# A change to a kernel

A Trainium2 kernel in Tile for eight cores. Each change is traced through the code before it is run; then its result is given, and at the end why.

## The inputs

From the reference program:

~~~python
kernel_name = 'mk_seq_postln_d1_jaxref_r4_8d1ddb'
~~~

The reference program's inputs, by name, type and shape, before any split over the cores:

~~~text
L0_attn_x: bfloat16 [4, 1024, 512]
L0_attn_Wq: bfloat16 [512, 1024]
L0_attn_Wk: bfloat16 [512, 256]
L0_attn_Wv: bfloat16 [512, 256]
L0_attn_Wo: bfloat16 [1024, 512]
L0_attn_lambda_q1: bfloat16 [32]
L0_attn_lambda_k1: bfloat16 [32]
L0_attn_lambda_q2: bfloat16 [32]
L0_attn_lambda_k2: bfloat16 [32]
L0_attn_gn_w: bfloat16 [1024]
L0_attn_gn_b: bfloat16 [1024]
L0_ffn_W_up: bfloat16 [2048, 512]
L0_ffn_W_gate: bfloat16 [2048, 512]
L0_ffn_W_down: bfloat16 [512, 2048]
~~~

## The kernel

This version passes the check below.

~~~python
import math
import ml_dtypes
import numpy as np
import concourse.bass as bass
import concourse.tile as tile
from concourse import mybir
BF = mybir.dt.bfloat16
F32 = mybir.dt.float32
I32 = mybir.dt.int32
ACT = mybir.ActivationFunctionType
ALU = mybir.AluOpType
AX = mybir.AxisListType
ENG = mybir.EngineType
GROUP = [list(range(8))]
T = 1024
SCALE = 1.0 / math.sqrt(32.0)
RL_LO = 1e-30
RL_HI = 1e20
def input_shard_spec():
    j = ("core_b", "hbm")
    r = ("core_a", "core_b", "hbm")
    return {
        "L0_attn_Wq": (None, j),
        "L0_attn_Wk": (None, j),
        "L0_attn_Wv": (None, j),
        "L0_attn_gn_w": (j,),
        "L0_attn_gn_b": (j,),
        "L0_ffn_W_up": (r, None),
        "L0_ffn_W_gate": (r, None),
        "L0_ffn_W_down": (None, r),
    }
def _tables():
    d = np.arange(128) % 32
    inv = 1.0 / 10000.0 ** ((d // 2) * 2 / 32.0)
    ang = inv[:, None] * np.arange(T)[None, :]
    cossin = np.concatenate([np.cos(ang), np.sin(ang)], axis=1)
    rot = np.zeros((128, 128), np.float32)
    for p in range(0, 128, 2):
        rot[p + 1, p] = -1.0
        rot[p, p + 1] = 1.0
    ident = np.eye(128, dtype=np.float32)
    blk = np.kron(np.eye(2), np.ones((64, 64))).astype(np.float32) / 64.0
    bf = ml_dtypes.bfloat16
    return cossin.astype(bf), np.concatenate([rot, ident], axis=1).astype(bf), blk
class Slots:
    def tile(self, *a, **k):
        return self.pool.tile(*a, **k)
class Two:
    def __init__(self, pool):
        self.pool, self.order, self.held = pool, ["m0", "m1"], set()
        self.used, self.step = {}, 0
    def free(self):
        for t in self.order:
            if t not in self.held:
                return t, self.used.get(t) == self.step
        return None, True
    def tile(self, shape, dtype, tag=None, name=None, hold=False):
        t, _ = self.free()
        self.order.remove(t)
        self.order.append(t)
        self.used[t] = self.step
        if hold:
            self.held.add(t)
        tile = self.pool.tile(shape, dtype, tag=t, name=name)
        self.last = t
        return tile
    def close(self, t):
        self.held.discard(t)
        self.used[t] = self.step
def kernel(tc, ins, outs):
    nc = tc.nc
    x = ins["L0_attn_x"]
    out = outs[0]
    cossin_np, rotid_np, blk_np = _tables()
    cs_d = nc.inline_tensor(cossin_np, name="cs_tab")
    ri_d = nc.inline_tensor(rotid_np, name="ri_tab")
    bo_d = nc.inline_tensor(blk_np, name="bo_tab")
    with (
        tc.tile_pool(name="const", bufs=1) as cp,
        tc.tile_pool(name="big", bufs=5) as bp,
        tc.tile_pool(name="work", bufs=2) as wp,
        tc.tile_pool(name="psM", bufs=1, space=bass.MemoryType.PSUM) as psM_,
        tc.manual_schedule(engines={ENG.PE, ENG.Activation, ENG.Pool, ENG.DVE}),
    ):
        pid = nc.sync.partition_id()
        psS = Slots()
        psM = Two(psM_)
        xt = [bp.tile([128, 8, 512], BF, tag="big", name=f"x{b}") for b in range(2)]
        xsrc = [x[bass.ds((pid // 4) * 2 + b, 1), :, :].rearrange("o (n p) d -> p (o n) d", p=128) for b in range(2)]
        cs_src = cs_d[:, :].rearrange("p (c t) -> p c t", c=2)
        rotid = cp.tile([128, 256], BF, name="rotid")
        rot = rotid[:, 0:128]
        ident = rotid[:, 128:256]
        wk1 = cp.tile([128, 4, 64], BF, name="wk1")
        wq = cp.tile([128, 4, 256], BF, name="wq")
        wv = cp.tile([128, 4, 64], BF, name="wv")
        cs = cp.tile([128, 2, T], BF, name="cs")
        wnat = bp.tile([128, 4, 1024], BF, tag="big", name="wnat")
        wu_n = wnat[:, 0, :].rearrange("p (n d) -> p n d", n=2)
        wg_n = wnat[:, 1, :].rearrange("p (n d) -> p n d", n=2)
        wd_n = wnat[:, 2, :].rearrange("p (n d) -> p n d", n=4)
        lam4 = cp.tile([128, 4, 32], BF, name="lam4")
        gnwb = cp.tile([128, 2, 2], BF, name="gnwb")
        bones = cp.tile([128, 128], F32, name="bones")
        wo = cp.tile([128, 8, 512], BF, name="wo")
        xres = cp.tile([128, 4, 512], BF, name="xres")
        nc.scalar.dma_start(out=rotid[:], in_=ri_d[:, :])
        nc.scalar.dma_start(out=wk1[:], in_=ins["L0_attn_Wk"][:, :].rearrange("(k p) f -> p k f", p=128))
        nc.scalar.dma_start(out=wq[:], in_=ins["L0_attn_Wq"][:, :].rearrange("(k p) f -> p k f", p=128))
        def load_x(b, n0):
            for n in range(n0, n0 + 4, 2):
                nc.sync.dma_start(out=xt[b][:, n : n + 2, :], in_=xsrc[b][:, n : n + 2, :])
        load_x(0, 0)
        nc.sync.dma_start(out=cs[:, :, 0:512], in_=cs_src[:, :, 0:512])
        nc.sync.dma_start(out=wv[:], in_=ins["L0_attn_Wv"][:, :].rearrange("(k p) f -> p k f", p=128))
        load_x(0, 4)
        nc.sync.dma_start(out=cs[:, :, 512:T], in_=cs_src[:, :, 512:T])
        for n, k in enumerate(("q1", "k1", "q2", "k2")):
            nc.sync.dma_start(out=lam4[:, n, :], in_=ins["L0_attn_lambda_" + k][None, :].to_broadcast([128, 32]))
        nc.sync.dma_start(out=wu_n, in_=ins["L0_ffn_W_up"][:, :].rearrange("(n p) d -> p n d", p=128))
        nc.sync.dma_start(out=wg_n, in_=ins["L0_ffn_W_gate"][:, :].rearrange("(n p) d -> p n d", p=128))
        nc.sync.dma_start(out=wd_n, in_=ins["L0_ffn_W_down"][:, :].rearrange("(n p) e -> p n e", p=128))
        load_x(1, 0)
        load_x(1, 4)
        nc.sync.dma_start(out=gnwb[:, 0, :], in_=ins["L0_attn_gn_w"][:].rearrange("(b p) -> p b", p=128))
        nc.sync.dma_start(out=gnwb[:, 1, :], in_=ins["L0_attn_gn_b"][:].rearrange("(b p) -> p b", p=128))
        nc.sync.dma_start(out=bones[:], in_=bo_d[:, :])
        nc.sync.dma_start(out=wo[:], in_=ins["L0_attn_Wo"][:, :].rearrange("(k p) d -> p k d", p=128))
        nc.sync.dma_start(out=xres[:], in_=x[:, bass.ds(pid * 128, 128), :].rearrange("b p d -> p b d"))
        warm = cp.tile([128, 512], BF, name="warm")
        nc.vector.memset(warm[:], 0.0)
        vaug = [cp.tile([128, 8, 65], BF, name=f"va{b}") for b in range(2)]
        neghalf = cp.tile([128, 2], F32, name="neghalf")
        nc.gpsimd.memset(neghalf[:], -0.5)
        for b in range(2):
            nc.gpsimd.memset(vaug[b][:, :, 64:65], 1.0)
        onesf = cp.tile([128, 128], F32, name="onesf")
        nc.gpsimd.memset(onesf[:], 1.0 / (2048 * 512))
        tri = cp.tile([128, 128], BF, name="tri")
        nc.gpsimd.memset(tri[:], 1.0)
        nc.gpsimd.affine_select(out=tri[:], in_=tri[:], pattern=[[1, 128]], compare_op=ALU.is_ge, fill=0.0, base=0, channel_multiplier=-1)
        one1 = cp.tile([128, 1], F32, name="one1")
        nc.gpsimd.memset(one1[:], 1.0)
        wk = cp.tile([128, 4, 2, 64], BF, name="wk")
        for c in range(2):
            nc.vector.tensor_copy(out=wk[:, :, c, :], in_=wk1[:])
        qk = [cp.tile([128, 3, T], BF, name=f"qr{b}") for b in range(2)]
        class Project:
            def __init__(self, b):
                self.b = b
                self.xT = bp.tile([128, 4, T], BF, tag="big", name=f"xT{b}")
                self.state = {}
            def xpose(self, n, act=False):
                b = self.b
                pt = psM.tile([128, 2, 4, 128], BF, tag="m", name=f"pt{b}_{n}")
                for a in range(2):
                    for k in range(4):
                        nc.tensor.transpose(pt[:, a, k, :], xt[b][:, n + a, k * 128 : (k + 1) * 128], ident)
                dst = self.xT[:, :, n * 128 : (n + 2) * 128].rearrange("p k (a c) -> p a k c", a=2)
                if act:
                    nc.scalar.copy(out=dst, in_=pt[:])
                else:
                    nc.vector.tensor_copy(out=dst, in_=pt[:])
            def proj(self, h, blk, dense=False):
                b = self.b
                if dense:
                    pp = psS.tile([128, 2, 512], F32, tag="S", name=f"pp{b}{h}{blk}")
                    dst, rdst = pp[:, 0, :], pp[:, 1, :]
                else:
                    pp = psM.tile([128, 512], F32, tag="m", name=f"pp{b}{h}{blk}")
                    dst, rdst = pp[:], None
                for k in range(4):
                    w = wk[:, k, :, :] if blk == 2 else wq[:, k, blk * 128 : (blk + 1) * 128]
                    nc.tensor.matmul(dst, lhsT=w, rhs=self.xT[:, k, h * 512 : (h + 1) * 512], start=(k == 0), stop=(k == 3))
                def evac():
                    qs = wp.tile([128, 512], BF, tag="qs", bufs=3, name=f"qs{b}{h}{blk}")
                    nc.scalar.copy(out=qs[:], in_=dst)
                    t1 = wp.tile([128, 512], BF, tag="t1", name=f"t1{b}{h}{blk}")
                    eng = nc.vector if dense else nc.gpsimd
                    eng.tensor_tensor(out=t1[:], in0=qs[:], in1=cs[:, 0, h * 512 : h * 512 + 512], op=ALU.mult)
                    self.state[h, blk] = (qs, t1, rdst)
                if dense:
                    evac()
                else:
                    return evac
            def rope(self, h, blk):
                b, qr = self.b, qk[self.b]
                qs, t1, pr = self.state.pop((h, blk))
                if pr is None:
                    prt = psM.tile([128, 512], F32, tag="m", name=f"pr{b}{h}{blk}")
                    pr = prt[:]
                nc.tensor.matmul(pr, lhsT=rot, rhs=qs[:], start=True, stop=True)
                t2 = wp.tile([128, 512], BF, tag="t2", name=f"t2{b}{h}{blk}")
                nc.vector.tensor_tensor(out=t2[:], in0=pr, in1=cs[:, 1, h * 512 : h * 512 + 512], op=ALU.mult)
                nc.vector.tensor_tensor(out=qr[:, blk, h * 512 : (h + 1) * 512], in0=t1[:], in1=t2[:], op=ALU.add)
            def vproj(self, h):
                b = self.b
                pv = psM.tile([128, 4, 64], F32, tag="m", name=f"pv{b}{h}")
                for n in range(4):
                    for k in range(4):
                        nc.tensor.matmul(pv[:, n, :], lhsT=self.xT[:, k, (4 * h + n) * 128 : (4 * h + n + 1) * 128], rhs=wv[:, k, :], start=(n == 0 and k == 0), stop=(k == 3), skip_group_check=True)
                nc.vector.tensor_copy(out=vaug[b][:, 4 * h : 4 * h + 4, 0:64], in_=pv[:])
            def half_dense(self, h):
                self.xpose(4 * h)
                self.xpose(4 * h + 2, act=True)
                self.proj(h, 2, True)
                self.proj(h, 0, True)
                self.rope(h, 2)
                self.proj(h, 1, True)
                self.rope(h, 0)
                self.vproj(h)
                self.rope(h, 1)
            def dense(self):
                self.xpose(0)
                self.xpose(2, act=True)
                self.proj(0, 2, True)
                self.proj(0, 0, True)
                self.rope(0, 2)
                self.xpose(4)
                self.proj(0, 1, True)
                self.rope(0, 0)
                self.xpose(6, act=True)
                self.vproj(0)
                self.rope(0, 1)
                self.proj(1, 2, True)
                self.proj(1, 0, True)
                self.rope(1, 2)
                if self.b == 0:
                    ternary_abs(0)
                self.proj(1, 1, True)
                self.rope(1, 0)
                if self.b == 0:
                    ternary_abs(1)
                self.vproj(1)
                self.rope(1, 1)
                if self.b == 0:
                    ternary_abs(2)
            def half_units(self, h):
                u = [lambda n=n: self.xpose(4 * h + 2 * n) for n in range(2)]
                u.append(lambda: self.proj(h, 2))
                u.append(lambda: self.vproj(h))
                u.append(lambda: self.rope(h, 2))
                u.append(lambda: self.proj(h, 0))
                u.append(lambda: self.rope(h, 0))
                u.append(lambda: self.proj(h, 1))
                u.append(lambda: self.rope(h, 1))
                return u
        W = {}
        W["part"] = cp.tile([128, 3], F32, name="wpart")
        def ternary_abs(n):
            nc.scalar.activation(out=wnat[:, 3, :], in_=wnat[:, n, :], func=ACT.Abs, accum_out=W["part"][:, n : n + 1])
        def ternary_gather():
            allp = cp.tile([128, 8, 3], F32, name="allp")
            with tc.collective(replica_groups=GROUP, shared_outs=[allp[:]], sems=1) as cc:
                (s0,) = cc.sems
                inc = cc.remote_dma_broadcast_einops(allp[:], W["part"][:], remote_sem=s0, repeat="R p f -> S p R f")
                cc.wait_inc(s0, inc, acquire=[allp[:]])
            W["allp"] = allp
        def ternary_scale():
            tot = cp.tile([128, 3], F32, name="wtot")
            nc.vector.tensor_reduce(out=tot[:], in_=W["allp"][:].rearrange("p r f -> p f r"), axis=AX.X, op=ALU.add)
            pw = psM.tile([128, 512], F32, tag="m", name="pw")
            nc.tensor.matmul(pw[:, 0:3], lhsT=onesf[:], rhs=tot[:], start=True, stop=True)
            sc = cp.tile([128, 3], F32, name="wsc")
            nc.vector.tensor_scalar(out=sc[:], in0=pw[:, 0:3], scalar1=1e-8, scalar2=None, op0=ALU.add)
            th = cp.tile([128, 2, 3], F32, name="wth")
            nc.vector.tensor_scalar(out=th[:, 0, :], in0=sc[:], scalar1=0.5, scalar2=None, op0=ALU.mult)
            nc.vector.tensor_scalar(out=th[:, 1, :], in0=sc[:], scalar1=-0.5, scalar2=None, op0=ALU.mult)
            ssum = cp.tile([128, 1], F32, name="ssum")
            nc.vector.tensor_tensor(out=ssum[:], in0=sc[:, 1:2], in1=sc[:, 2:3], op=ALU.mult)
            nc.vector.tensor_tensor(out=ssum[:], in0=ssum[:], in1=th[:, 0, 0:1], op=ALU.mult)
            W["th"], W["ssum"] = th, ssum
            W["wsend"] = bp.tile([128, 3072], BF, tag="big", name="wsend")
        def ternary_quant(n, half):
            sl = slice(half * 512, half * 512 + 512)
            w, c, th = wnat[:, n, sl], wnat[:, 3, sl], W["th"]
            nc.vector.tensor_scalar(out=c, in0=w, scalar1=th[:, 0, n : n + 1], scalar2=None, op0=ALU.is_gt)
            nc.vector.tensor_scalar(out=w, in0=w, scalar1=th[:, 1, n : n + 1], scalar2=-1.0, op0=ALU.is_ge, op1=ALU.add)
            nc.gpsimd.tensor_tensor(out=w, in0=w, in1=c, op=ALU.add)
        def ternary_pose(n):
            tq = wnat[:, n, :]
            na, nb = (2, 4) if n < 2 else (4, 2)
            ws = W["wsend"][:, n * 1024 : (n + 1) * 1024].rearrange("p (k a c) -> p a k c", k=nb, a=na)
            pt = psM.tile([128, na, nb, 128], BF, tag="m", name=f"wtp{n}")
            for i in range(na):
                for k in range(nb):
                    s = (i * nb + k) * 128
                    nc.tensor.transpose(pt[:, i, k, :], tq[:, s : s + 128], ident)
            nc.vector.tensor_copy(out=ws, in_=pt[:])
        def ternary_send():
            wall = cp.tile([128, 8, 3072], BF, name="wall")
            with tc.collective(replica_groups=GROUP, shared_outs=[wall[:]], sems=1) as cc:
                (s0,) = cc.sems
                inc = cc.remote_dma_broadcast_einops(wall[:], W["wsend"][:], remote_sem=s0, repeat="R p f -> S p R f")
                cc.wait_inc(s0, inc, acquire=[wall[:]])
            W["wall"] = wall
        OTs = [bp.tile([128, 2, T], BF, tag="OT", bufs=2, name=f"OT{b}") for b in range(2)]
        bst = [cp.tile([128, 2, 4, 6], F32, name=f"bst{b}") for b in range(2)]
        rls = [cp.tile([128, 16, 4], F32, name=f"rl{b}") for b in range(2)]
        Os = {}
        late = []
        seen = [set(), set()]
        quads = []
        for b in range(2):
            for i in range(7, 3, -1):
                for blk in range(2):
                    for ii in (i, 7 - i):
                        quads += [(b, ii, blk, j) for j in range(ii + 1)]
        quartets = [quads[n : n + 4] for n in range(0, len(quads), 4)]
        NS = len(quads) // 3
        HALF = NS // 2
        LAG = 2
        Stile, etile, accs = {}, {}, {}
        def scores(u):
            S = psS.tile([128, 3, 4, 128], F32, tag="S", name=f"S{u}")
            for q in range(4):
                for s in range(3):
                    k, rg = divmod(3 * u + s, 4)
                    b, i, blk, j = quartets[k][q]
                    qr = qk[b]
                    ps = slice(rg * 32, rg * 32 + 32)
                    nc.tensor.matmul(
                        S[:, s, q, :],
                        lhsT=qr[ps, 2, j * 128 : (j + 1) * 128],
                        rhs=qr[ps, blk, i * 128 : (i + 1) * 128],
                        start=True, stop=True, skip_group_check=True,
                    )
            Stile[u] = S
        post = []
        def flush():
            while post:
                post.pop(0)()
        def exps(u):
            e = wp.tile([128, 3, 4, 128], BF, tag="e", bufs=6, name=f"e{u}")
            nc.scalar.activation(out=e[:].rearrange("p s q t -> p (s q t)"), in_=Stile.pop(u)[:].rearrange("p s q t -> p (s q t)"), func=ACT.Exp, scale=SCALE)
            flush()
            etile[u] = e
        def mask(u):
            for k in range(3 * u // 4, (3 * u + 2) // 4 + 1):
                s0, s1 = max(4 * k - 3 * u, 0), min(4 * k + 4 - 3 * u, 3)
                for q, (b, i, blk, j) in enumerate(quartets[k]):
                    if j == i:
                        dg = etile[u][:, s0:s1, q, :]
                        nc.vector.tensor_tensor(out=dg, in0=dg, in1=tri[:, None, :].to_broadcast([128, s1 - s0, 128]), op=ALU.mult)
        def av(n, step):
            k, q = divmod(n, 4)
            b, i, blk, j = quartets[k][q]
            if j == 0:
                t, busy = psM.free()
                if t is None or (busy and ready(n) >= step - LAG):
                    return False
                accs[b, i, blk] = psM.tile([128, 4, 65], F32, hold=True, name=f"acc{b}{i}{blk}"), psM.last
            acc, t = accs[b, i, blk]
            for m in range(4):
                u, s = divmod(4 * k + m, 3)
                nc.tensor.matmul(
                    acc[:, m, :], lhsT=etile[u][:, s, q, :], rhs=vaug[b][:, j, :],
                    start=(j == 0 and m == 0), stop=(j == i), skip_group_check=True,
                )
            if j == i:
                psM.close(t)
                finish_block(b, i, blk, acc)
                if blk == 1:
                    late.append((step + 2, b, lambda: transpose_O(b, i)))
            return True
        def ready(n):
            return (4 * (n // 4) + 3) // 3
        def finish_block(b, i, blk, acc):
            if blk == 0:
                Os[b, i] = wp.tile([128, 2, 128], BF, tag="O", bufs=4, name=f"O{b}{i}")
            O = Os[b, i]
            rl = rls[b][:, 2 * i + blk, :]
            ac = wp.tile([128, 4, 65], F32, tag="ac", bufs=4, name=f"ac{b}{i}{blk}")
            nc.vector.tensor_copy(out=ac[:], in_=acc[:])
            nc.vector.reciprocal(out=rl, in_=ac[:, :, 64])
            cf = wp.tile([128, 4], F32, tag="cf", bufs=4, name=f"cf{b}{i}{blk}")
            nc.vector.tensor_tensor(out=cf[:], in0=rl, in1=lamrow[:], op=ALU.mult)
            nrm = wp.tile([128, 2, 2, 64], F32, tag="nrm", bufs=3, name=f"nrm{b}{i}{blk}")
            nc.gpsimd.tensor_tensor(out=nrm[:].rearrange("p a m f -> p (a m) f"), in0=ac[:, :, 0:64], in1=cf[:, :, None].to_broadcast([128, 4, 64]), op=ALU.mult)
            nc.gpsimd.tensor_tensor(out=O[:, blk, :].rearrange("p (a f) -> p a f", a=2), in0=nrm[:, :, 0, :], in1=nrm[:, :, 1, :], op=ALU.add)
        def transpose_O(b, i):
            O, OT = Os.pop((b, i)), OTs[b]
            po = psM.tile([128, 2, 128], BF, tag="m", name=f"po{b}{i}")
            for blk in range(2):
                nc.tensor.transpose(po[:, blk, :], O[:, blk, :], ident)
            nc.vector.tensor_copy(out=OT[:, :, i * 128 : (i + 1) * 128], in_=po[:])
            seen[b].add(i)
            q = i // 2
            if 2 * q in seen[b] and 2 * q + 1 in seen[b]:
                for blk in range(2):
                    nc.vector.bn_stats(out=bst[b][:, blk, q, :], in_=OT[:, blk, q * 256 : (q + 1) * 256])
        def guard_check(b):
            ext = cp.tile([128, 2], F32, name=f"ext{b}")
            flat = rls[b][:].rearrange("p a m -> p (a m)")
            nc.vector.tensor_reduce(out=ext[:, 0:1], in_=flat, axis=AX.X, op=ALU.min)
            nc.vector.tensor_reduce(out=ext[:, 1:2], in_=flat, axis=AX.X, op=ALU.max)
            tot = cp.tile([128, 1], F32, name=f"rsum{b}")
            nc.vector.tensor_reduce(out=tot[:], in_=flat, axis=AX.X, op=ALU.add)
            bad = cp.tile([128, 1], F32, name=f"bad{b}")
            nc.vector.tensor_scalar(out=bad[:], in0=ext[:, 0:1], scalar1=RL_LO, scalar2=None, op0=ALU.is_ge)
            nc.vector.scalar_tensor_tensor(out=bad[:], in0=ext[:, 1:2], scalar=RL_HI, in1=bad[:], op0=ALU.is_le, op1=ALU.mult)
            nc.vector.scalar_tensor_tensor(out=bad[:], in0=tot[:], scalar=64 * RL_HI, in1=bad[:], op0=ALU.is_le, op1=ALU.mult)
            nc.vector.tensor_scalar(out=bad[:], in0=bad[:], scalar1=-1.0, scalar2=1.0, op0=ALU.mult, op1=ALU.add)
            W["bad", b] = bad
        def guard_flag(b):
            bad = W["bad", b]
            pb = psM.tile([1, 1], F32, tag="m", name=f"pb{b}")
            nc.tensor.matmul(pb[:], lhsT=bad[:], rhs=one1[:], start=True, stop=True)
            flag = cp.tile([1, 1], I32, name=f"flag{b}")
            nc.vector.tensor_copy(out=flag[:], in_=pb[:])
            W["flag", b] = flag
        def guard(b):
            flag = W["flag", b]
            rv = nc.values_load(flag[0:1, 0:1], skip_runtime_bounds_check_because="only compared with zero")
            with tc.If(rv > 0):
                exact_attention(b)
        def exact_attention(b):
            qr, va, OT = qk[b], vaug[b], OTs[b]
            qflat = qr[:].rearrange("p c t -> p (c t)")
            OTflat = OT[:].rearrange("p c t -> p (c t)")
            sx = bp.tile([128, T], F32, tag="big", name=f"xs{b}")
            xe = bp.tile([128, 2, T], BF, tag="big", name=f"xe{b}")
            msk = bp.tile([128, 2 * T], F32, tag="big", name=f"xk{b}")
            mx = wp.tile([128, 1], F32, tag="xm", bufs=1, name=f"xm{b}")
            rl = wp.tile([128, 4], F32, tag="xrl", bufs=1, name=f"xrl{b}")
            nrm = wp.tile([128, 2, 2, 64], F32, tag="xn", bufs=1, name=f"xn{b}")
            O = wp.tile([128, 128], BF, tag="xO", bufs=1, name=f"xO{b}")
            qsel = wp.tile([128, 128], BF, tag="xq", bufs=1, name=f"xq{b}")
            nc.gpsimd.memset(msk[:], 0.0)
            nc.gpsimd.affine_select(out=msk[:], in_=msk[:], pattern=[[-1, 2 * T]], compare_op=ALU.is_ge, fill=-3.0e38, base=T, channel_multiplier=1)
            with tc.For_i(0, 2) as blk:
                with tc.For_i(0, 8) as i:
                    acc = psM.tile([128, 4, 65], F32, hold=True, name=f"xacc{b}")
                    tacc = psM.last
                    nc.vector.tensor_copy(out=qsel[:], in_=qflat[:, bass.ds(blk * T + i * 128, 128)])
                    for rg in range(4):
                        ps = slice(rg * 32, rg * 32 + 32)
                        for h in range(2):
                            Sx = psM.tile([128, 512], F32, tag="m", name=f"xS{b}{rg}{h}")
                            nc.tensor.matmul(Sx[:], lhsT=qsel[ps, :], rhs=qr[ps, 2, h * 512 : (h + 1) * 512], start=True, stop=True)
                            nc.vector.tensor_tensor(out=sx[:, h * 512 : (h + 1) * 512], in0=Sx[:], in1=msk[:, bass.ds(T - i * 128 + h * 512, 512)], op=ALU.add)
                        nc.vector.tensor_reduce(out=mx[:], in_=sx[:], axis=AX.X, op=ALU.max)
                        nc.vector.tensor_scalar(out=sx[:], in0=sx[:], scalar1=mx[:, 0:1], scalar2=None, op0=ALU.subtract)
                        nc.scalar.activation(out=xe[:, 0, :], in_=sx[:], func=ACT.Exp, scale=SCALE)
                        pt = psM.tile([128, 8, 128], BF, tag="m", name=f"xp{b}{rg}")
                        for j in range(8):
                            nc.tensor.transpose(pt[:, j, :], xe[:, 0, j * 128 : (j + 1) * 128], ident)
                        nc.vector.tensor_copy(out=xe[:, 1, :], in_=pt[:].rearrange("p a b -> p (a b)"))
                        for j in range(8):
                            nc.tensor.matmul(acc[:, rg, :], lhsT=xe[:, 1, j * 128 : (j + 1) * 128], rhs=va[:, j, :], start=(rg == 0 and j == 0), stop=(j == 7), skip_group_check=True)
                    nc.vector.reciprocal(out=rl[:], in_=acc[:, :, 64])
                    nc.vector.tensor_tensor(out=nrm[:].rearrange("p a m f -> p (a m) f"), in0=acc[:, :, 0:64], in1=rl[:, :, None].to_broadcast([128, 4, 64]), op=ALU.mult)
                    nc.vector.scalar_tensor_tensor(
                        out=O[:].rearrange("p (a f) -> p a f", a=2),
                        in0=nrm[:, :, 1, :], scalar=nlam[:, 0:1], in1=nrm[:, :, 0, :], op0=ALU.mult, op1=ALU.add,
                    )
                    psM.close(tacc)
                    po = psM.tile([128, 128], BF, tag="m", name=f"xpo{b}")
                    nc.tensor.transpose(po[:], O[:], ident)
                    nc.vector.tensor_copy(out=OTflat[:, bass.ds(blk * T + i * 128, 128)], in_=po[:])
            for q in range(4):
                for blk in range(2):
                    nc.vector.bn_stats(out=bst[b][:, blk, q, :], in_=OT[:, blk, q * 256 : (q + 1) * 256])
        def group_norm_a(b):
            mv = cp.tile([128, 2, 2], F32, name=f"mv{b}")
            for blk in range(2):
                nc.vector.bn_aggr(out=mv[:, blk, :], in_=bst[b][:, blk, :, :].rearrange("p a b -> p (a b)"))
            sq = cp.tile([128, 2, 1], F32, name=f"sq{b}")
            nc.vector.tensor_tensor(out=sq[:], in0=mv[:, :, 0:1], in1=mv[:, :, 0:1], op=ALU.mult)
            nc.vector.tensor_tensor(out=mv[:, :, 1:2], in0=mv[:, :, 1:2], in1=sq[:], op=ALU.add)
            W["mv", b] = mv
        def group_norm_b(b):
            mv, OT = W["mv", b], OTs[b]
            pg = psM.tile([128, 512], F32, tag="m", name=f"pg{b}")
            nc.tensor.matmul(pg[:, 0:4], lhsT=bones[:], rhs=mv[:].rearrange("p a b -> p (a b)"), start=True, stop=True)
            gs = cp.tile([128, 2, 2], F32, name=f"gs{b}")
            nc.vector.tensor_copy(out=gs[:].rearrange("p a b -> p (a b)"), in_=pg[:, 0:4])
            gv = cp.tile([128, 2], F32, name=f"gv{b}")
            nc.vector.tensor_tensor(out=gv[:], in0=gs[:, :, 0], in1=gs[:, :, 0], op=ALU.mult)
            nc.vector.tensor_tensor(out=gv[:], in0=gs[:, :, 1], in1=gv[:], op=ALU.subtract)
            nc.vector.tensor_scalar(out=gv[:], in0=gv[:], scalar1=1e-5, scalar2=None, op0=ALU.add)
            nc.gpsimd.tensor_tensor(out=gv[:], in0=gv[:], in1=neghalf[:], op=ALU.pow)
            ga = cp.tile([128, 2], F32, name=f"ga{b}")
            nc.vector.tensor_tensor(out=ga[:], in0=gv[:], in1=gn08[:, 0, :], op=ALU.mult)
            gc = cp.tile([128, 2], F32, name=f"gc{b}")
            nc.vector.tensor_tensor(out=gc[:], in0=gs[:, :, 0], in1=ga[:], op=ALU.mult)
            nc.vector.tensor_tensor(out=gc[:], in0=gn08[:, 1, :], in1=gc[:], op=ALU.subtract)
            snd = bp.tile([128, 8, 256], BF, tag="snd", bufs=1, name=f"snd{b}")
            for blk in range(2):
                nc.vector.tensor_scalar(
                    out=snd[:, :, blk * 128 : (blk + 1) * 128],
                    in0=OT[:, blk, :].rearrange("p (r t) -> p r t", r=8),
                    scalar1=ga[:, blk : blk + 1], scalar2=gc[:, blk : blk + 1], op0=ALU.mult, op1=ALU.add,
                )
            W["snd", b] = snd
        def norm_send(b):
            snd = W["snd", b]
            rcv = cp.tile([128, 8, 256], BF, name=f"rcv{b}")
            col = tc.collective(replica_groups=GROUP, shared_outs=[rcv[:]], sems=1)
            cc = col.__enter__()
            (s0,) = cc.sems
            inc = cc.remote_dma_broadcast_einops(rcv[:], snd[:], remote_sem=s0, rearrange="R p S f -> S p R f")
            rcvs[b] = rcv
            def arrive():
                cc.wait_inc(s0, inc, acquire=[rcv[:]])
                col.__exit__(None, None, None)
            return arrive
        rcvs = {}
        def layernorm(u, o, nm):
            st = wp.tile([128, 6], F32, tag="lnst", name=f"lnst{nm}")
            nc.vector.bn_stats(out=st[:], in_=u)
            mv = wp.tile([128, 2], F32, tag="lnmv", name=f"lnmv{nm}")
            nc.vector.bn_aggr(out=mv[:], in_=st[:])
            rs = wp.tile([128, 1], F32, tag="lnrs", name=f"lnrs{nm}")
            nc.vector.tensor_scalar(out=rs[:], in0=mv[:, 1:2], scalar1=1e-5, scalar2=None, op0=ALU.add)
            nc.gpsimd.tensor_tensor(out=rs[:], in0=rs[:], in1=neghalf[:, 0:1], op=ALU.pow)
            return lambda: nc.vector.tensor_scalar(out=o, in0=u, scalar1=mv[:, 0:1], scalar2=rs[:, 0:1], op0=ALU.subtract, op1=ALU.mult)
        class Ffn:
            open, ln = False, None
            def __init__(self, b):
                self.b = b
                self.x1 = cp.tile([128, 2, 512], BF, name=f"x1{b}")
                self.x1T = cp.tile([128, 4, 256], BF, name=f"x1T{b}")
                self.hid = None
                self.y2 = cp.tile([128, 2, 512], BF, name=f"y2{b}")
                self.oall = {}
            def wo(self, g, k0, n):
                b, rcv = self.b, rcvs[self.b]
                if k0 == 0:
                    self.py, self.tpy = psM.tile([128, 512], F32, hold=True, name=f"py{b}{g}"), psM.last
                py, self.open = self.py, k0 + n < 8
                for k in range(k0, k0 + n):
                    s, blk = g * 4 + k // 2, k % 2
                    nc.tensor.matmul(py[:], lhsT=rcv[:, s, blk * 128 : (blk + 1) * 128], rhs=wo[:, k, :], start=(k == 0), stop=(k == 7))
                if not self.open:
                    psM.close(self.tpy)
                    u = wp.tile([128, 512], F32, tag="u", name=f"u{b}{g}")
                    nc.vector.tensor_tensor(out=u[:], in0=py[:], in1=xres[:, 2 * g + b, :], op=ALU.add)
                    self.ln = layernorm(u[:], self.x1[:, g, :], f"a{b}{g}")
            def norm(self):
                ln, self.ln = self.ln, None
                ln()
            def pose(self, g):
                b = self.b
                pt = psM.tile([128, 4, 128], BF, tag="m", name=f"px{b}{g}")
                for k in range(4):
                    nc.tensor.transpose(pt[:, k, :], self.x1[:, g, k * 128 : (k + 1) * 128], ident)
                nc.vector.tensor_copy(out=self.x1T[:, :, g * 128 : (g + 1) * 128], in_=pt[:])
            def expert(self, r):
                b, wall, th_ = self.b, W["wall"], W["th"]
                if self.hid is None:
                    self.hid = bp.tile([128, 16, 256], BF, tag="big", name=f"hid{b}")
                pu = psS.tile([128, 2, 512], F32, tag="S", name=f"pu{b}{r}")
                for w in range(2):
                    for q in range(2):
                        for k in range(4):
                            o = w * 1024 + k * 256 + q * 128
                            nc.tensor.matmul(
                                pu[:, w, q * 256 : (q + 1) * 256], lhsT=wall[:, r, o : o + 128], rhs=self.x1T[:, k, :],
                                start=(k == 0 and q == 0), stop=(k == 3), skip_group_check=True,
                            )
                th = wp.tile([128, 512], F32, tag="th", name=f"th{b}{r}")
                nc.scalar.activation(out=th[:], in_=pu[:, 0, :], func=ACT.Tanh, scale=th_[:, 0, 0:1])
                ug = wp.tile([128, 512], F32, tag="ug", name=f"ug{b}{r}")
                nc.vector.scalar_tensor_tensor(out=ug[:], in0=th[:], scalar=1.0, in1=pu[:, 0, :], op0=ALU.add, op1=ALU.mult)
                nc.vector.tensor_tensor(out=self.hid[:, 2 * r : 2 * r + 2, :].rearrange("p a t -> p (a t)"), in0=ug[:], in1=pu[:, 1, :], op=ALU.mult)
            def down(self, g):
                b, wall = self.b, W["wall"]
                self.pd = psM.tile([128, 512], F32, tag="m", name=f"pd{b}{g}")
                for k in range(16):
                    nc.tensor.matmul(self.pd[:], lhsT=self.hid[:, k, g * 128 : (g + 1) * 128], rhs=wall[:, k // 2, 2048 + (k % 2) * 512 : 2048 + (k % 2) * 512 + 512], start=(k == 0), stop=(k == 15))
                z = wp.tile([128, 512], F32, tag="u", name=f"z{b}{g}")
                nc.vector.scalar_tensor_tensor(out=z[:], in0=self.pd[:], scalar=W["ssum"][:, 0:1], in1=self.x1[:, g, :], op0=ALU.mult, op1=ALU.add)
                layernorm(z[:], self.y2[:, g, :], f"b{b}{g}")()
            def gather_out(self, g):
                oall = bp.tile([128, 8, 512], BF, tag="big", name=f"oall{self.b}{g}")
                col = tc.collective(replica_groups=GROUP, shared_outs=[oall[:]], sems=1)
                cc = col.__enter__()
                (s0,) = cc.sems
                inc = cc.remote_dma_broadcast_einops(oall[:], self.y2[:, g, :], remote_sem=s0, repeat="R p f -> S p R f")
                def store():
                    cc.wait_inc(s0, inc, acquire=[oall[:]])
                    col.__exit__(None, None, None)
                    nc.sync.dma_start(out=out[2 * g + self.b, :, :].rearrange("(r p) d -> p r d", p=128), in_=oall[:])
                return store
        with tc.tile_pool(name="psA", bufs=3, space=bass.MemoryType.PSUM) as psS.pool:
            pwarm = psS.tile([128, 2, 512], F32, tag="S", name="pwarm")
            for n in range(10):
                nc.tensor.matmul(pwarm[:, n % 2, :], lhsT=warm[:, 0:128], rhs=warm[:], start=True, stop=True)
            P0, P1 = Project(0), Project(1)
            P0.dense()
            P1.dense()
        lprod = cp.tile([128, 2, 32], F32, name="lprod")
        lsum = cp.tile([128, 2], F32, name="lsum")
        lexp = cp.tile([128, 2], F32, name="lexp")
        nlam = cp.tile([128, 1], F32, name="nlam")
        lamrow = cp.tile([128, 4], F32, name="lamrow")
        gn08 = cp.tile([128, 2, 2], F32, name="gn08")
        def lambdas():
            nc.vector.tensor_tensor(out=lprod[:], in0=lam4[:, 0:4:2, :], in1=lam4[:, 1:4:2, :], op=ALU.mult)
            nc.vector.tensor_reduce(out=lsum[:], in_=lprod[:], axis=AX.X, op=ALU.add)
            nc.scalar.activation(out=lexp[:], in_=lsum[:], func=ACT.Exp)
            nc.vector.tensor_tensor(out=nlam[:], in0=lexp[:, 1:2], in1=lexp[:, 0:1], op=ALU.subtract)
            nc.vector.tensor_scalar(out=nlam[:], in0=nlam[:], scalar1=-0.2, scalar2=None, op0=ALU.add)
            nc.vector.memset(lamrow[:], 1.0)
            nc.vector.tensor_copy(out=lamrow[:, 1:4:2], in_=nlam[:].to_broadcast([128, 2]))
        ffn0, ffn1 = Ffn(0), Ffn(1)
        fill = []
        tern = [(7, ternary_scale)] + [(12 + 3 * n, lambda n=n: ternary_pose(n)) for n in range(3)]
        arrive = [None, None]
        NQ = len(quads)
        GATE = NQ // 2 + 8
        def pop(u):
            bank, busy = psM.free()
            if ffn0.ln and not ffn0.open:
                ffn0.norm()
            if fill and ffn0.open:
                fill.pop(0)()
            elif not bank:
                return
            elif late and late[0][0] <= u - (3 if busy else 0):
                late.pop(0)[2]()
            elif busy:
                return
            elif tern and tern[0][0] <= u:
                tern.pop(0)[1]()
            elif fill:
                fill.pop(0)()
        with tc.tile_pool(name="psB", bufs=2, space=bass.MemoryType.PSUM) as psS.pool:
            scores(0)
            n = u = 0
            stage, t0 = 0, 0
            while n < NQ:
                psM.step = u
                if u < NS:
                    exps(u)
                if u + 1 < NS:
                    scores(u + 1)
                if u == 0:
                    lambdas()
                    ternary_gather()
                pop(u)
                m = 0
                while n < NQ and m < 5 and ready(n) <= u - LAG and not (n == GATE and stage < 2) and av(n, u):
                    n += 1
                    m += 1
                if 9 <= u < 15:
                    ternary_quant((u - 9) // 2, (u - 9) % 2)
                if u >= 20 and not tern and "wall" not in W:
                    ternary_send()
                if u == 21:
                    nc.vector.tensor_scalar(out=gn08[:], in0=gnwb[:], scalar1=0.8, scalar2=None, op0=ALU.mult)
                if stage == 0 and n > NQ // 2:
                    guard_check(0)
                    stage = 1
                elif stage == 1 and n == GATE and not (late and late[0][1] == 0):
                    guard_flag(0)
                    guard(0)
                    group_norm_a(0)
                    stage, t0 = 2, u
                elif stage == 2 and psM.free()[0]:
                    group_norm_b(0)
                    stage = 3
                elif stage == 3:
                    arrive[0] = norm_send(0)
                    stage, t0 = 4, u
                elif stage == 4 and u == t0 + 5:
                    arrive[0]()
                    for g in range(2):
                        fill += [lambda g=g, k0=k0: ffn0.wo(g, k0, 3 if k0 < 6 else 2) for k0 in (0, 3, 6)]
                    fill += [lambda: ffn0.pose(0), lambda: ffn0.pose(1)]
                if u < NS:
                    mask(u)
                u += 1
            print("LEFT", len(fill), u, t0)
            while fill or ffn0.ln:
                if ffn0.ln and not ffn0.open:
                    ffn0.norm()
                if fill:
                    fill.pop(0)()
        with tc.tile_pool(name="psC", bufs=3, space=bass.MemoryType.PSUM) as psS.pool:
            experts = [lambda r=r: ffn0.expert(r) for r in range(8)]
            def more():
                if experts:
                    experts.pop(0)()
            more()
            while late:
                late.pop(0)[2]()
            guard_check(1)
            more()
            more()
            guard_flag(1)
            more()
            guard(1)
            group_norm_a(1)
            more()
            group_norm_b(1)
            more()
            arrive[1] = norm_send(1)
            while experts:
                more()
            ffn0.down(0)
            arrive[1]()
            for g in range(2):
                ffn1.wo(g, 0, 8)
                ffn1.norm()
            ffn0.down(1)
            ffn1.pose(0)
            ffn1.pose(1)
            ffn0.gather_out(0)()
            ffn0.gather_out(1)()
            for r in range(8):
                ffn1.expert(r)
            for g in range(2):
                ffn1.down(g)
                ffn1.gather_out(g)()
~~~

## The check

Each version is built for the chip and then run in the instruction-level simulator with its race detector on. The run must end, and the outputs must be finite and agree with the reference within bounds. A version can fail by a data race, a semaphore race, a deadlock, NaN or inf, wrong values, a read of memory that it has not written, or a refusal by the build. The simulator fills memory that was never written with NaN and refuses most reads of bytes that still belong to an earlier tile. Tile gives a tile its slot at its first write; tiles of one tag take their slots in the order in which the code first writes them, while other ready work may be reordered; a deadlock over slots is found when the kernel is built.

## Change 1, to the kernel above

~~~diff
--- before.py
+++ after.py
@@ -176,7 +176,7 @@
                     qs = wp.tile([128, 512], BF, tag="qs", bufs=3, name=f"qs{b}{h}{blk}")
                     nc.scalar.copy(out=qs[:], in_=dst)
                     t1 = wp.tile([128, 512], BF, tag="t1", name=f"t1{b}{h}{blk}")
-                    eng = nc.vector if dense else nc.gpsimd
+                    eng = nc.vector if blk == 2 else nc.gpsimd
                     eng.tensor_tensor(out=t1[:], in0=qs[:], in1=cs[:, 0, h * 512 : h * 512 + 512], op=ALU.mult)
                     self.state[h, blk] = (qs, t1, rdst)
                 if dense:
@@ -211,8 +211,9 @@
                 self.vproj(h)
                 self.rope(h, 1)
             def dense(self):
-                self.xpose(0)
-                self.xpose(2, act=True)
+                if self.b == 0:
+                    self.xpose(0)
+                    self.xpose(2, act=True)
                 self.proj(0, 2, True)
                 self.proj(0, 0, True)
                 self.rope(0, 2)
@@ -226,10 +227,12 @@
                 self.proj(1, 0, True)
                 self.rope(1, 2)
                 if self.b == 0:
+                    P1.xpose(0)
                     ternary_abs(0)
                 self.proj(1, 1, True)
                 self.rope(1, 0)
                 if self.b == 0:
+                    P1.xpose(2, act=True)
                     ternary_abs(1)
                 self.vproj(1)
                 self.rope(1, 1)
@@ -298,7 +301,7 @@
         bst = [cp.tile([128, 2, 4, 6], F32, name=f"bst{b}") for b in range(2)]
         rls = [cp.tile([128, 16, 4], F32, name=f"rl{b}") for b in range(2)]
         Os = {}
-        late = []
+        late, lazy = [], []
         seen = [set(), set()]
         quads = []
         for b in range(2):
@@ -331,7 +334,7 @@
             while post:
                 post.pop(0)()
         def exps(u):
-            e = wp.tile([128, 3, 4, 128], BF, tag="e", bufs=6, name=f"e{u}")
+            e = wp.tile([128, 3, 4, 128], BF, tag="e", bufs=5, name=f"e{u}")
             nc.scalar.activation(out=e[:].rearrange("p s q t -> p (s q t)"), in_=Stile.pop(u)[:].rearrange("p s q t -> p (s q t)"), func=ACT.Exp, scale=SCALE)
             flush()
             etile[u] = e
@@ -388,9 +391,11 @@
             q = i // 2
             if 2 * q in seen[b] and 2 * q + 1 in seen[b]:
                 for blk in range(2):
-                    nc.vector.bn_stats(out=bst[b][:, blk, q, :], in_=OT[:, blk, q * 256 : (q + 1) * 256])
+                    lazy.append(lambda blk=blk: nc.vector.bn_stats(out=bst[b][:, blk, q, :], in_=OT[:, blk, q * 256 : (q + 1) * 256]))
         def guard_check(b):
             ext = cp.tile([128, 2], F32, name=f"ext{b}")
+            while lazy and b == 1:
+                lazy.pop(0)()
             flat = rls[b][:].rearrange("p a m -> p (a m)")
             nc.vector.tensor_reduce(out=ext[:, 0:1], in_=flat, axis=AX.X, op=ALU.min)
             nc.vector.tensor_reduce(out=ext[:, 1:2], in_=flat, axis=AX.X, op=ALU.max)
@@ -507,11 +512,11 @@
             return arrive
         rcvs = {}
         def layernorm(u, o, nm):
-            st = wp.tile([128, 6], F32, tag="lnst", name=f"lnst{nm}")
+            st = wp.tile([128, 6], F32, tag="lnst", bufs=3, name=f"lnst{nm}")
             nc.vector.bn_stats(out=st[:], in_=u)
-            mv = wp.tile([128, 2], F32, tag="lnmv", name=f"lnmv{nm}")
+            mv = wp.tile([128, 2], F32, tag="lnmv", bufs=3, name=f"lnmv{nm}")
             nc.vector.bn_aggr(out=mv[:], in_=st[:])
-            rs = wp.tile([128, 1], F32, tag="lnrs", name=f"lnrs{nm}")
+            rs = wp.tile([128, 1], F32, tag="lnrs", bufs=3, name=f"lnrs{nm}")
             nc.vector.tensor_scalar(out=rs[:], in0=mv[:, 1:2], scalar1=1e-5, scalar2=None, op0=ALU.add)
             nc.gpsimd.tensor_tensor(out=rs[:], in0=rs[:], in1=neghalf[:, 0:1], op=ALU.pow)
             return lambda: nc.vector.tensor_scalar(out=o, in0=u, scalar1=mv[:, 0:1], scalar2=rs[:, 0:1], op0=ALU.subtract, op1=ALU.mult)
@@ -534,7 +539,7 @@
                     nc.tensor.matmul(py[:], lhsT=rcv[:, s, blk * 128 : (blk + 1) * 128], rhs=wo[:, k, :], start=(k == 0), stop=(k == 7))
                 if not self.open:
                     psM.close(self.tpy)
-                    u = wp.tile([128, 512], F32, tag="u", name=f"u{b}{g}")
+                    u = wp.tile([128, 512], F32, tag="u", bufs=3, name=f"u{b}{g}")
                     nc.vector.tensor_tensor(out=u[:], in0=py[:], in1=xres[:, 2 * g + b, :], op=ALU.add)
                     self.ln = layernorm(u[:], self.x1[:, g, :], f"a{b}{g}")
             def norm(self):
@@ -542,7 +547,8 @@
                 ln()
             def pose(self, g):
                 b = self.b
-                pt = psM.tile([128, 4, 128], BF, tag="m", name=f"px{b}{g}")
+                pool, tag = (psM, "m") if b == 0 else (psS, "S")
+                pt = pool.tile([128, 4, 128], BF, tag=tag, name=f"px{b}{g}")
                 for k in range(4):
                     nc.tensor.transpose(pt[:, k, :], self.x1[:, g, k * 128 : (k + 1) * 128], ident)
                 nc.vector.tensor_copy(out=self.x1T[:, :, g * 128 : (g + 1) * 128], in_=pt[:])
@@ -559,19 +565,23 @@
                                 pu[:, w, q * 256 : (q + 1) * 256], lhsT=wall[:, r, o : o + 128], rhs=self.x1T[:, k, :],
                                 start=(k == 0 and q == 0), stop=(k == 3), skip_group_check=True,
                             )
-                th = wp.tile([128, 512], F32, tag="th", name=f"th{b}{r}")
-                nc.scalar.activation(out=th[:], in_=pu[:, 0, :], func=ACT.Tanh, scale=th_[:, 0, 0:1])
-                ug = wp.tile([128, 512], F32, tag="ug", name=f"ug{b}{r}")
-                nc.vector.scalar_tensor_tensor(out=ug[:], in0=th[:], scalar=1.0, in1=pu[:, 0, :], op0=ALU.add, op1=ALU.mult)
-                nc.vector.tensor_tensor(out=self.hid[:, 2 * r : 2 * r + 2, :].rearrange("p a t -> p (a t)"), in0=ug[:], in1=pu[:, 1, :], op=ALU.mult)
+                def evac():
+                    th = wp.tile([128, 512], F32, tag="th", name=f"th{b}{r}")
+                    nc.scalar.activation(out=th[:], in_=pu[:, 0, :], func=ACT.Tanh, scale=th_[:, 0, 0:1])
+                    ug = wp.tile([128, 512], F32, tag="ug", name=f"ug{b}{r}")
+                    nc.vector.scalar_tensor_tensor(out=ug[:], in0=th[:], scalar=1.0, in1=pu[:, 0, :], op0=ALU.add, op1=ALU.mult)
+                    nc.vector.tensor_tensor(out=self.hid[:, 2 * r : 2 * r + 2, :].rearrange("p a t -> p (a t)"), in0=ug[:], in1=pu[:, 1, :], op=ALU.mult)
+                return evac
             def down(self, g):
                 b, wall = self.b, W["wall"]
                 self.pd = psM.tile([128, 512], F32, tag="m", name=f"pd{b}{g}")
                 for k in range(16):
                     nc.tensor.matmul(self.pd[:], lhsT=self.hid[:, k, g * 128 : (g + 1) * 128], rhs=wall[:, k // 2, 2048 + (k % 2) * 512 : 2048 + (k % 2) * 512 + 512], start=(k == 0), stop=(k == 15))
-                z = wp.tile([128, 512], F32, tag="u", name=f"z{b}{g}")
+            def rest(self, g):
+                b = self.b
+                z = wp.tile([128, 512], F32, tag="u", bufs=3, name=f"z{b}{g}")
                 nc.vector.scalar_tensor_tensor(out=z[:], in0=self.pd[:], scalar=W["ssum"][:, 0:1], in1=self.x1[:, g, :], op0=ALU.mult, op1=ALU.add)
-                layernorm(z[:], self.y2[:, g, :], f"b{b}{g}")()
+                return layernorm(z[:], self.y2[:, g, :], f"b{b}{g}")
             def gather_out(self, g):
                 oall = bp.tile([128, 8, 512], BF, tag="big", name=f"oall{self.b}{g}")
                 col = tc.collective(replica_groups=GROUP, shared_outs=[oall[:]], sems=1)
@@ -640,7 +650,7 @@
                     lambdas()
                     ternary_gather()
                 pop(u)
-                m = 0
+                m, n0 = 0, n
                 while n < NQ and m < 5 and ready(n) <= u - LAG and not (n == GATE and stage < 2) and av(n, u):
                     n += 1
                     m += 1
@@ -654,6 +664,8 @@
                     guard_check(0)
                     stage = 1
                 elif stage == 1 and n == GATE and not (late and late[0][1] == 0):
+                    while lazy:
+                        lazy.pop(0)()
                     guard_flag(0)
                     guard(0)
                     group_norm_a(0)
@@ -669,10 +681,11 @@
                     for g in range(2):
                         fill += [lambda g=g, k0=k0: ffn0.wo(g, k0, 3 if k0 < 6 else 2) for k0 in (0, 3, 6)]
                     fill += [lambda: ffn0.pose(0), lambda: ffn0.pose(1)]
-                if u < NS:
-                    mask(u)
+                if 1 <= u <= NS:
+                    mask(u - 1)
+                if lazy and (len(lazy) > 4 or n == n0 or psM.step not in psM.used.values()):
+                    lazy.pop(0)()
                 u += 1
-            print("LEFT", len(fill), u, t0)
             while fill or ffn0.ln:
                 if ffn0.ln and not ffn0.open:
                     ffn0.norm()
@@ -680,15 +693,17 @@
                     fill.pop(0)()
         with tc.tile_pool(name="psC", bufs=3, space=bass.MemoryType.PSUM) as psS.pool:
             experts = [lambda r=r: ffn0.expert(r) for r in range(8)]
+            evacs = []
             def more():
                 if experts:
-                    experts.pop(0)()
+                    evacs.append(experts.pop(0)())
+                while evacs:
+                    evacs.pop(0)()
             more()
             while late:
                 late.pop(0)[2]()
             guard_check(1)
-            more()
-            more()
+            evacs += [experts.pop(0)() for _ in range(2)]
             guard_flag(1)
             more()
             guard(1)
@@ -700,17 +715,23 @@
             while experts:
                 more()
             ffn0.down(0)
+            z0 = ffn0.rest(0)
             arrive[1]()
-            for g in range(2):
-                ffn1.wo(g, 0, 8)
-                ffn1.norm()
+            ffn1.wo(0, 0, 8)
+            z0()
+            n0, ffn1.ln = ffn1.ln, None
+            ffn1.wo(1, 0, 8)
+            n0()
             ffn0.down(1)
+            ffn1.norm()
             ffn1.pose(0)
             ffn1.pose(1)
+            ffn0.rest(1)()
             ffn0.gather_out(0)()
             ffn0.gather_out(1)()
             for r in range(8):
-                ffn1.expert(r)
+                ffn1.expert(r)()
             for g in range(2):
                 ffn1.down(g)
+                ffn1.rest(g)()
                 ffn1.gather_out(g)()
~~~

### Trace

**Step 1. The hunks.**
- `evac` in `proj`: the t1 product moves to GpSimd unless `blk == 2`. Touches tags `qs` and `t1`.
- `dense`: batch 1's `xpose(0)` and `xpose(2)` are issued inside `P0.dense()`. Touches `xT1` and the psM banks.
- `lazy`: `bn_stats` into `bst` is deferred, and drained in `guard_check(1)`, before `guard_flag(0)`, and at the loop end.
- `e`: 6 slots become 5. `mask(u)` becomes `mask(u - 1)` one step later.
- `lnst`, `lnmv`, `lnrs`, `u`: 3 slots each.
- `pose` for batch 1 uses psS tag `S`.
- `expert` returns `evac`; `down` is split into `down` and `rest`; the tail is reordered.

**Step 2. GpSimd t1.** Operands `qs`, `cs`, `t1` are all SBUF, bf16, 128 partitions. GpSimd has no PSUM access, and `qs` is the ScalarE copy out of PSUM, so the operands are legal. Tag `t1` has 2 slots: proj(0,2), proj(0,0), then rope(0,2) frees the first, proj(0,1) takes it, rope(0,0) frees the second. At most two are live. The DVE reader in `rope` takes t1 as a tile, so the cross-engine wait is Tile's.

**Step 3. Early transposes.** Is `P1` bound when `P0.dense()` names it? `P0, P1 = Project(0), Project(1)` comes first. `P1.dense` starts with `proj(0, 2)`, which reads `xT1` columns 0 to 511; the moved `xpose(0)` and `xpose(2)` write exactly those. Tag `big` has 5 slots: x0, wnat, x1, xT0, xT1, so neither xT waits. x1's DMA waits on no compute, so PE stalling on it makes no cycle. psM has nothing held here.

**Step 4. Five e slots: can `exps(u)` wait for an `av` queued too late?** `exps(u)` needs every read of `e(u-5)`. PE runs in code order and `scores(u+2)` needs `exps(u)`'s S slot (2 slots). A reader of `e(s)` issued at step s+6 or later would therefore close a cycle; up to s+5 is free.

There are 144 quads, NS = 48, GATE = 80. Quartet k reads e from s = 4k//3 to s+1, and is eligible at s+3. Run with banks A and B:
- u=3: n to 4. u=4: n=8. u=5: n=12. u=7: `ternary_scale` takes a bank, n=16.
- u=8: quad 16 closes, 17 finds a busy bank and is refused, n=17. u=9: quads 17 to 21. Quartet 4 (s=5) is finished at 9 = s+4.
- u=10: n=24. u=11: n=25, refused. u=12: n=30. u=13: n=35. u=14: n=36. u=16: n=42, refused. u=17: n=45. Quartet 10 (s=13) ends at 17.
- u=19: 52. u=20: 56. u=21: 59. u=23: 64. u=25: 72. u=27: 76. u=28: 80.

**Step 5. The gate.** Could `n == GATE and stage < 2` hold quartet 20 (s=26) past step 31? At u=27, n=76 > 72 runs `guard_check(0)`. At u=28, n=80; `late` was emptied by `transpose_O(0,4)` at 26 and `transpose_O(0,3)` at 27, so stage becomes 2 in that step. Quad 80 runs at u=29 = s+3. No hold.

**Step 6. Second half.** `norm_send` comes at u=30, `arrive` at 35. `ffn0.wo` holds a bank over u=36 to 38 and 41 to 43. Results: u=36 n=102, u=37 n=106, u=38 n=108, u=40 n=114, u=41 n=117, u=43 n=123, u=44 n=126, u=45 n=131, u=46 n=132, u=48 n=140, u=49 n=144. The worst quartets (24, 25, 26, 32) end at s+4. All reads of `e(u-5)` are thus even traced before `exps(u)`; the cycle never forms.

**Step 7. The late mask.** Does an `av` at step u read an unmasked tile? `ready(n) <= u - LAG` limits it to `e(u-2)`, masked at the end of step u-1. The last, `mask(47)`, runs at u=48 under `1 <= u <= NS`; the loop reaches 49, and quartet 35 (ready 47) waits for u=49. Every diagonal is masked before use.

**Step 8. Deferred `bn_stats`.** Each closure keeps `b`, `q`, `OT` of its own `transpose_O` call and binds `blk`. Batch 0: additions at u=15, 16, 26 and 27 make 8, two are popped at 26 and 27, and six are drained at 28 before `guard_flag(0)`, `guard(0)` and `group_norm_a(0)`. Batch 1: `while late` issues the last two transposes, then `guard_check(1)` drains before `group_norm_a(1)`. All four `q` of `bst` are written, and `exact_attention`'s own rewrite stays later than the drained ones.

**Step 9. Experts.** `S` in psC has 3 slots of 2 banks; psM has 2 banks, total 8. Expert 0 is evacuated at once; 1 and 2 are issued without evacuation; `more()` issues 3, taking expert 0's freed slot, then runs the evacuations of 1, 2, 3 in order. No fourth live tile. `evac` closes over `pu`, `r`, `b`, `th_`, and its `th` is local. The first write of `hid0` still precedes `guard(1)`, so the order within `big` is unchanged there.

**Step 10. The tail.** psM: pd00 in one bank, py10 in the other, py11 on the first after `rest(0)` has read pd00, pd01 on the second after py10's add. The next psM tile is `ffn1.down(0)`, after `rest(1)` has read pd01. `self.pd` is overwritten by `down(1)` only after `rest(0)`. Tag `u`: z00, u10, u11, then z01 on z00's slot, whose last reader `z0()` is issued earlier. `lnmv` and `lnrs` follow the same count of three. `n0` keeps the first `ffn1.ln` before `wo(1, 0, 8)` replaces it, and `ffn1.norm()` runs the second, so both halves of `x1` exist before `pose`. `y2[:, 0]` is written by `z0()` and `y2[:, 1]` by `rest(1)()`, both before the gathers.

`pose` for batch 1 writes a 1 KiB bf16 tile in a 4 KiB `S` slot, 512 unit-step elements; the transposes pair on aligned words. No open accumulation shares those banks.

**Step 11. Space.** One e slot returns 3072 bytes per partition; the extra `u` slot takes 2048, the LN tiles some tens. The total shrinks.

**Step 12. Weighing.** The riskiest access is `exps(u)` reusing a slot of five; it is closed by the run, where every quartet ends by s+4. No fault was found in the other hunks, so the forecast is that the version passes.

Verdict before the run: it passes the check (chance of passing: 90 in 100).

### Result

The version passed the check.

## Why change 1 passed

A near version deadlocked:

~~~text
concourse.bass_interp.DeadlockException: Deadlock detected!
Tile px11_3082 (needed by I-3083, InstMatmult from kernel.py::552) is waiting for a slot of tag 'm1' of pool 'psM' (bufs=1); all of that tag's slots are held by pd01_3058.
If the tiles on a line above must be live at the same time, raise bufs= for their tag or give some of them another tag.
Core 0, ins I-3084, InstMatmult from kernel.py::552 deadlocked waiting for instruction I-3083, InstMatmult from kernel.py::552 to start in instruction I-3084
Core 0, ins I-3085, InstMatmult from kernel.py::552 deadlocked waiting for instruction I-3084, InstMatmult from kernel.py::552 to start in instruction I-3085
[cut]
~~~

From that version to this one:

~~~diff
--- before.py
+++ after.py
@@ -548,5 +548,6 @@
             def pose(self, g):
                 b = self.b
-                pt = psM.tile([128, 4, 128], BF, tag="m", name=f"px{b}{g}")
+                pool, tag = (psM, "m") if b == 0 else (psS, "S")
+                pt = pool.tile([128, 4, 128], BF, tag=tag, name=f"px{b}{g}")
                 for k in range(4):
                     nc.tensor.transpose(pt[:, k, :], self.x1[:, g, k * 128 : (k + 1) * 128], ident)
~~~

The easiest place to break is the tail. `rest(1)`, which reads pd01, is now issued after `ffn1.pose(1)`. What keeps it right is `pool, tag = (psM, "m") if b == 0 else (psS, "S")`.

The near version still took the pose tiles from psM. Its tiles alternate: pd00 m0, py10 m1, py11 m0, pd01 m1, px10 m0, px11 m1. So px11 needs the bank of pd01, which is freed by the VectorE read in `rest`. That read stands behind px11's own `tensor_copy` in the VectorE order which `tc.manual_schedule` keeps. The copy needs the transposes and the transposes need the slot: a cycle. The message names the slot half, px11 waiting for 'm1' held by pd01; the VectorE half follows from the code.

With tag S of psC, three slots serve the two poses, since `while experts: more()` has issued every evacuation of batch 0. The next psM tile is the pd of `ffn1.down(0)`, traced after `ffn0.rest(1)()`.

The rule comes from code and message: a one-slot tile's release must not be queued behind an instruction that needs the slot. In the starting kernel `down(1)` contained that read, ahead of both poses.

The trace in hindsight. The deciding step is 10: its bank order pd00, py10, py11, pd01 recounts correctly, and "The next psM tile is `ffn1.down(0)`, after `rest(1)` has read pd01" is what prevents the cycle. It did not spell out the cycle that psM poses would form.

Step 6 is false in "The worst quartets (24, 25, 26, 32) end at s+4". In that half quartets 22, 23, 28, 29, 30, 31 and 33 end at s+4 too: 23 has s=30 and ends at 34, 28 has s=37 and ends at 41, 33 has s=44 and ends at 48. The bound of s+4 stands, and the printed values of n recount.

The pass settles the doubts about five e slots, the delayed mask and the drained `bn_stats` for the simulator; a chip was not run.

To carry over. When a PSUM tile's evacuation is split off and issued later, list the tiles allocated in between from the same one-slot tags. Check that none needs that bank while its own evacuation stands ahead of the delayed one on the same in-order engine.
